# A change to a kernel

A Trainium2 kernel in raw Bass. Each change is traced through the code before it is run; then its result is given, and at the end why.

## The inputs

From the reference program:

~~~python
kernel_name = 'mk_recurrent_d2_jaxref_r8_d492d1'
~~~

The reference program's inputs, by name, type and shape:

~~~text
L0_attn_x: float32 [16, 256, 128]
L0_attn_A: float32 [64, 64]
L0_attn_Bw: float32 [64, 128]
L0_attn_Bb: float32 [64]
L0_attn_Cw: float32 [128, 64]
L0_attn_Cb: float32 [128]
L0_attn_Dw: float32 [128, 128]
L0_attn_Db: float32 [128]
L0_attn_W_ih: float32 [384, 128]
L0_attn_b_ih: float32 [384]
L0_attn_W_hh: float32 [384, 128]
L0_attn_b_hh: float32 [384]
L0_attn_proj_w: float32 [128, 128]
L0_attn_proj_b: float32 [128]
L0_attn_gate_w: float32 [2, 128]
L0_attn_gate_b: float32 [2]
L0_ffn_Wr: float32 [128, 8]
L0_ffn_W1: float32 [8, 128, 512]
L0_ffn_b1: float32 [8, 512]
L0_ffn_W2: float32 [8, 512, 128]
L0_ffn_b2: float32 [8, 128]
L1_attn_wq: float32 [1024, 128]
L1_attn_bq: float32 [1024]
L1_attn_wk: float32 [1024, 128]
L1_attn_bk: float32 [1024]
L1_attn_wv: float32 [1024, 128]
L1_attn_bv: float32 [1024]
L1_attn_wo: float32 [128, 1024]
L1_attn_bo: float32 [128]
L1_ffn_router_w: float32 [160, 128]
L1_ffn_expert_bias: float32 [160]
L1_ffn_w_gate: float32 [160, 64, 128]
L1_ffn_w_down: float32 [160, 128, 64]
L1_ffn_w_gate_shared: float32 [64, 128]
L1_ffn_w_down_shared: float32 [128, 64]
~~~

## The kernel

This version passes the check below. Parts that the changes do not touch are left out, as marked.

~~~python
from contextlib import ExitStack
import numpy as np
import concourse.bass as bass
from concourse import mybir
ALU = mybir.AluOpType
ACT = mybir.ActivationFunctionType
F32 = mybir.dt.float32
BF16 = mybir.dt.bfloat16
I32 = mybir.dt.int32
F32R = mybir.dt.float32r
U8 = mybir.dt.uint8
AX_X = mybir.AxisListType.X
P = 128
B, T = 16, 256
NTOK = B * T
NT = NTOK // P
NG = NTOK // 512
# ... lines 18 to 23 left out
STEPS_MOE = UNITS0 * E0 * 4
STEPS_BEFORE = 56
STEPS_ROUTING = 16
STEPS_RESIDENT = 0
EPS = 1e-5
HEADS, HD = 16, 64
PAIRS = HEADS // 2
E1, TOPK1, F1 = 160, 8, 64
SLOT_TILES = -(-(NTOK * TOPK1 // P + E1 // 2) // 8) * 8
SLOTS = SLOT_TILES * P
NBODY = SLOT_TILES // 8
HB = B // 2
BIG = 65536.0
class Count:
    def __init__(self, sem):
        self.sem, self.n = sem, 0
    def raised_by(self, ins):
        self.n += 1
        ins.then_inc(self.sem, 1)
        return self.n
def build(nc, x, gin_w, half_w, misc_w, cols, rows, b2, w1, b1, w2,
          attn_w, attn_cols, attn_rows, router, router_row, w_gate, w_down, shared_gate, shared_down,
          jcols, sel_w, iotas, out):
    with ExitStack() as ctx:
# ... lines 48 to 51 left out
        def sem(name):
            return ctx.enter_context(nc.semaphore(name))
        x_tok = sb("x_tok", [P, NT, P])
        xn_buf = sb("xn_buf", [P, NT * W0])
        xn_tok = xn_buf[:, 0:NT * P].rearrange("p (n d) -> p n d", d=P)
        xn_wide = xn_buf[:, :].rearrange("p (n d) -> p n d", d=W0)
        xn0, xn0_ids = xn_wide[:, :, 0:P], xn_wide[:, :, P:W0].bitcast(I32)
# ... lines 59 to 66 left out
        ident, upper, ones = misc[:, 0:128], misc[:, 128:256], misc[:, 256:384]
# ... lines 68 to 109 left out
        squares = gin[:, 3, :, :].rearrange("p b t -> p (b t)")
# ... lines 111 to 122 left out
        chosen = under("chosen", 0, [P, NT, E1], BF16)
        gate1 = sb("gate1", [P, E1 * F1])
        down_stack = ExitStack()
        down1 = down_stack.enter_context(nc.sbuf_tensor("down1", [P, E1 // 2, P], F32))
        down_stack.close()
        comb = sb("comb", [P, NT, E1])
        place = sb("place", [P, NT, E1])
# ... lines 130 to 141 left out
        place8 = sb("place8", [P, NT, TOPK1])
        slot = sb("slot", [P, NT, TOPK1], I32)
        w8 = sb("w8", [P, NT, TOPK1])
        top8 = sb("top8", [P, NT, TOPK1])
        pair_row = sb("pair_row", [1, 4 * P], U8)
        edge = sb("edge", [P, SLOT_TILES])
        iota = sb("iota", [P, P + E1 // 2])
        slot_iota, pair_iota = iota[:, 0:P], iota[:, P:P + E1 // 2]
# ... lines 150 to 155 left out
        rT = small[:, 0:E1]
        cnt_f, cnt_inc, cnt_even, first_odd = (small[:, E1 + E1 // 2 * k:E1 + E1 // 2 * (k + 1)] for k in range(4))
        sel_f = small[:, E1:E1 + 63]
        cnt_i = small[:, 3 * E1:3 * E1 + E1 // 2].bitcast(I32)
        rrow, offs = small[0:1, 4 * E1:5 * E1], small[:, 5 * E1:6 * E1]
        junk = small[:, 6 * E1:8 * E1].rearrange("p (k e) -> p k e", e=E1)
        par_row = small[:, 8 * E1:8 * E1 + 4 * P]
        bias_b = par_row[0:65, 0:E1 // 2].bitcast(BF16)
        bf = small[:, 8 * E1 + 4 * P:].bitcast(BF16)
        upper_b, ones_b, sel_b = bf[:, 0:P], bf[:, P:2 * P], bf[:, 2 * P:2 * P + 63]
        tile_tot, tiles_ahead = bf[0:65, 320:320 + E1], bf[0:65, 320 + E1:320 + E1 + NT]
# ... lines 167 to 185 left out
        slots_x = xn_tok[:, 0:16, :].rearrange("p (u h s) d -> p u h (s d)", u=2, h=2)
        slots_xT = sb("slots_xT", [P, 2, 512])
        hid = sb("hid", [P, 2, 512])
        staged = xn_tok[:, 16:32, :].rearrange("p (u h s) d -> p u h (s d)", u=2, h=2)
# ... lines 190 to 192 left out
        ps_up = [bank("ps_up0"), bank("ps_up1")]
# ... lines 194 to 196 left out
        ps_qk, ps_v, ps_s, ps_ctx, ps_o = ps_rec[0], ps_rec[1], ps_up, ps_t[0], ps_t[1]
        x_loaded = [sem(f"x_loaded{c}") for c in range(4)]
        consts_loaded = sem("consts_loaded")
# ... lines 200 to 210 left out
        gin_act = sem("gin_act")
        gin_dve = sem("gin_dve")
        biases_ready = sem("biases_ready")
        cleared = sem("cleared")
        logits_ready = sem("logits_ready")
        routed0 = sem("routed0")
        exps_ready = sem("exps_ready")
        ranks_ready = sem("ranks_ready")
        zeroed0 = sem("zeroed0")
        row_scaled = sem("row_scaled")
        sil_ready = sem("sil_ready")
        gated = sem("gated")
        scattered0 = [sem("scattered0_even"), sem("scattered0_odd")]
        gathered0 = [sem("rows0_gathered_even"), sem("rows0_gathered_odd")]
        rnn_ready = sem("rnn_ready")
        ssm_ready = sem("ssm_ready")
        r_done = sem("r_done")
        n_done = sem("n_done")
        zv_done = sem("zv_done")
        thr_ready = sem("thr_ready")
        thzv_ready = sem("thzv_ready")
        sumn_ready = sem("sumn_ready")
        cand_ready = sem("cand_ready")
        x0_in = sem("x0_in")
        x0_turned = sem("x0_turned")
# ... lines 236 to 246 left out
        acc_final = sem("acc_final")
# ... lines 248 to 250 left out
        x1_ready = sem("x1_ready")
        stored = sem("stored")
        table_ready = sem("table_ready")
        attn_loaded = sem("attn_loaded")
        gate_loaded = sem("gate_loaded")
        experts_loaded = sem("experts_loaded")
        probs1_mm = sem("probs1_mm")
        probs1_ready = sem("probs1_ready")
        chosen_ready = sem("chosen_ready")
        counts_mm = sem("counts_mm")
        tot_ready = sem("tot_ready")
        place_mm = sem("place_mm")
        offs_ready = sem("offs_ready")
        slots_ready = sem("slots_ready")
        scattered = [sem("scattered_even"), sem("scattered_odd")]
        zeroed = sem("zeroed")
        table_stored = sem("table_stored")
        table_loaded = sem("table_loaded")
        bias_split = sem("bias_split")
        top_found = sem("top_found")
        marked = sem("marked")
        place_read = sem("place_read")
        xb_ready = sem("xb_ready")
        wq_scaled = sem("wq_scaled")
        w_split = sem("w_split")
        xr_high = sem("xr_high")
        xr_ready = sem("xr_ready")
# ... lines 278 to 291 left out
        out_done = sem("out_done")
        o_evicted = sem("o_evicted")
        weights_done = sem("weights_done")
        acc1_used = sem("acc1_used")
        own_ready = [sem("own_ready0"), sem("own_ready1")]
        shared_mm = sem("shared_mm")
        shared_ready = sem("shared_ready")
        shared_y = sem("shared_y")
        y1_filled = sem("y1_filled")
        y1_part = sem("y1_part")
        y1_silu = sem("y1_silu")
        y1_done = sem("y1_done")
        gathered = [sem(f"gathered{i}") for i in range(16)]
        x_in = [[sem(f"x_in{h}_{u}") for u in range(2)] for h in range(2)]
        x_turned, xT_ready, up1_done, silu1_done, hT_ready, down1_done, y_out, y_stored = (
            [sem(f"{name}{h}") for h in range(2)] for name in
            ("x_turned", "xT_ready", "up1_done", "silu1_done", "hT_ready",
             "down1_done", "y_out", "y_stored"))
        recip_done = sem("recip_done")
        inverse_done = sem("inverse_done")
        staged_by_pool = [sem("staged_by_pool0"), sem("staged_by_pool1")]
        xs_dram = nc.dram_tensor("xs_dram", (SLOTS, P), F32, kind="Internal").ap()
        ys_dram = nc.dram_tensor("ys_dram", (SLOTS, P), F32, kind="Internal").ap()
        xs0_dram = nc.dram_tensor("xs0_dram", (SLOTS0 + 2 * NTOK, W0), F32, kind="Internal").ap()
        ys0_dram = nc.dram_tensor("ys0_dram", (1 + 2 * NTOK, P), F32, kind="Internal").ap()
# ... lines 317 to 319 left out
        def pair_of(engine, reg, s):
            word = engine.snap(reg, min_val=0, max_val=2 ** 31 - 1)
            return nc.s_assert_within((word // 256 ** s) % 128, 0, E1 // 2 - 1,
# ... lines 323 to 325 left out
        def _(sp):
# ... lines 327 to 332 left out
            sp.wait_ge(consts_loaded, 16 * 7)
            with sp.Fori(0, SLOTS0 // 1024) as i:
                sp.dma_start(xs0_dram[bass.ds(i * 1024, 1024), :].rearrange("(p r) d -> p (r d)", p=P), zeros[:, :]) \
                    .then_inc(zeroed0, 16)
            for i in range(2 * NTOK // 1024):
                sp.dma_start(ys0_dram[1 + i * 1024:1025 + i * 1024, :].rearrange("(p r) d -> p (r d)", p=P),
                             zeros[:, 0:1024]).then_inc(rows_cleared, 16)
            with sp.Fori(0, SLOTS // 1024) as i:
                sp.dma_start(xs_dram[bass.ds(i * 1024, 1024), :].rearrange("(p r) d -> p (r d)", p=P), zeros[:, 0:1024]) \
                    .then_inc(zeroed, 16)
            def load_unit(g):
                sp.dma_start(slots0_x[:, :, :], xs0_dram[bass.ds(g * 256, 256), :].rearrange("(s p) d -> p s d", p=P)) \
                    .then_inc(x0_in, 16)
            for k in range(2):
                sp.wait_ge(scattered0[k], 16 * NT)
            load_unit(0)
            with sp.Fori(0, UNITS0 * E0) as g:
                sp.wait_ge(x0_turned, g + 1)
                sp.wait_ge(ids_kept, g + 1)
                load_unit((g + 1) % (UNITS0 * E0))
            sp.wait_ge(y0_stored, 32 * UNITS0 * E0)
            for g in range(NG):
                for k, dst in enumerate((xn_tok, second)):
                    row = 1 + k * NTOK + 512 * g
                    if g:
                        sp.wait_ge(gathered0[k], 16 * g)
# ... lines 359 to 365 stand in the diff
            sp.wait_ge(zeroed, 16 * (SLOTS // 1024))
            for dst, src in ((aw[:, :, :], attn_w.rearrange("p (k n) -> p k n", k=4)),
                             (acols[:, :, :], attn_cols.rearrange("p (k n) -> p k n", k=2)),
                             (sg_w[:, :], shared_gate), (sd_w[:, :], shared_down),
                             (arows[:, :], attn_rows.partition_broadcast(P))):
                sp.dma_start(dst, src).then_inc(attn_loaded, 16)
            sp.wait_ge(table_ready, 2)
            sp.dma_start(pair_dram.rearrange("(p c) -> p c", p=P), tile_u8[:, :]).then_inc(table_stored, 16)
            sp.dma_start(par_dram.rearrange("(p c) -> p c", p=P), tile_edge[:, :]).then_inc(table_stored, 16)
# ... lines 375 to 377 left out
            def load_gate(c):
                cols_c = slice(E1 * F1 // 4 * c, E1 * F1 // 4 * (c + 1))
                sp.dma_start(gate1[:, cols_c], w_gate[:, cols_c]).then_inc(gate_loaded, 16)
            def load_down(c):
                sp.wait_ge(weights_done, (8 * c + 8) * TOPK1)
                for k in (10 * c, E1 // 4 + 10 * c):
# ... lines 384 to 393 left out
                    .then_inc(x_in[h][u], 16)
            def store_rows(it, h):
                sp.wait_ge(y_out[h], it + 2)
                sp.dma_start(ys_dram[bass.ds(it * 1024 + h * 512, 512), :].rearrange("(s p) d -> p s d", p=P),
                             slots_y[:, h, :].rearrange("p (s d) -> p s d", d=P)).then_inc(y_stored[h], 16)
            def expert_turn(it, u, stores=True):
                for h in range(2):
                    sp.wait_ge(x_turned[h], it + 1)
                    load_slots((it + 2) % NBODY, h, u)
                    if stores:
                        store_rows(it - 2, h)
            for k in range(2):
                sp.wait_ge(scattered[k], 16 * NT * TOPK1 // 2)
            for u in range(2):
                for h in range(2):
                    load_slots(u, h, u)
            load_down(3)
            for h in range(2):
                sp.sem_inc(y_stored[h], 16)
            for u in range(2):
                expert_turn(u, u, False)
            with sp.Fori(1, NBODY // 2) as i:
                for u in range(2):
                    expert_turn(i * 2 + u, u)
# ... lines 418 to 421 left out
            for g in range(NG):
                sp.wait_ge(y1_done, g + 2)
                sp.dma_start(outd[:, 4 * g:4 * g + 4, :], x_tok[:, 4 * g:4 * g + 4, :]).then_inc(stored, 16)
            sp.wait_ge(stored, 16 * NG)
# ... lines 426 to 431 left out
        def _(pool):
# ... lines 433 to 439 left out
            pool.wait_ge(xn_ready, 4)
            pool.wait_ge(cleared, 1)
            nc.gpsimd.memset(hist_s[64:128, :, :], 2.0).then_inc(cleared, 1)
            pool.wait_ge(cleared, 2)
            pool.wait_ge(routed0, 3)
            pool.wait_ge(zeroed0, 16 * (SLOTS0 // 1024))
            pool.wait_ge(rnn_ready, STEPS_RESIDENT + 1)
            for n in range(NT):
# ... lines 448 to 455 stand in the diff
                pool.wait_ge(x0_in, 16 * (g + 1))
                nc.gpsimd.tensor_copy(row_ids[:, g % 2, :, :], slots0_x[:, :, P:W0].bitcast(I32)).then_inc(ids_kept, 1)
            pool.wait_ge(rows_cleared, 16 * (2 * NTOK // 1024))
            pool.sem_inc(rows_sent, 1)
            keep_ids(0)
            for g in range(UNITS0 * E0):
                pool.wait_ge(y0_out, g + 2)
                pool.wait_ge(ids_kept, g + 1)
                for c in range(2):
                    k = (g % UNITS0 * 2 + c) // (CAP0 // P)
# ... lines 466 to 481 left out
            for g in range(NG):
                tok = slice(512 * g, 512 * g + 512)
                pool.wait_ge(sil_ready, g // 2 + 1)
                pool.wait_ge(y_used, g + 1)
                nc.gpsimd.tensor_tensor(sil[:, tok], sil[:, tok], s_all[:, tok], ALU.mult).then_inc(gated, 1)
                pool.wait_ge(gated, 4 + g + 1)
                nc.gpsimd.tensor_tensor(x_all[:, tok], x_all[:, tok], sil[:, tok], ALU.add).then_inc(x1_ready, 1)
            w_qk = aw[:, 0:2, :].rearrange("p k n -> p (k n)")
            pool.wait_ge(wq_scaled, 3)
            nc.gpsimd.tensor_tensor(w_low[:, :], w_qk, w_qk_high[0].bitcast(F32), ALU.subtract).then_inc(w_split, 1)
            pool.wait_ge(zeroed, 16 * (SLOTS // 1024))
            for n in range(NT):
                pool.wait_ge(slots_ready, n // 8 + 1)
# ... lines 495 to 502 stand in the diff
            def stage(it, h, u, waits=True):
                pool.reg_load(pool_word[h], words[0:1, bass.ds(it * 2 + h, 1)])
                if waits:
                    pool.wait_ge(up1_done[h], it - 1)
                for s in range(4):
                    nc.gpsimd.tensor_copy(staged[:, u, h, P * s:P * s + P],
                                          gate1[:, bass.ds(pair_of(pool, pool_word[h], s) * P, P)]) \
                        .then_inc(staged_by_pool[h], 1)
            for k in range(2):
                pool.wait_ge(scattered[k], 16 * NT * TOPK1 // 2)
            pool.wait_ge(gate_loaded, 16 * 4)
            pool.wait_ge(table_loaded, 32)
            for u in range(2):
                for h in range(2):
                    stage(u, h, u, False)
            with pool.Fori(1, NBODY // 2) as i:
                for u in range(2):
                    for h in range(2):
                        stage(i * 2 + u, h, u)
            for h in range(2):
                pool.wait_ge(y_stored[h], 16 * (NBODY + 1))
            for i in range(NT * TOPK1):
                if i < 8:
                    pool.wait_ge(shared_mm, i + 1)
                elif i < 16 and i % 2 == 0:
                    pool.wait_ge(tr_done, 2 * HB * PAIRS + (i - 8) // 2)
                if i >= 16:
                    pool.wait_ge(acc1_used, i - 15)
                    if i % 2 == 0:
                        pool.wait_ge(tr_done, 2 * HB * PAIRS + (i - 16) // 2)
                if i >= 3:
                    pool.wait_ge(gathered[(i - 3) % 16], 16 * ((i - 3) // 16 + 1))
                nc.gpsimd.indirect_dma_start(rows_g[:, i % 16, :], None, ys_dram,
                                             bass.IndirectOffsetOnAxis(
                                                 ap=slot[:, i // TOPK1, i % TOPK1:i % TOPK1 + 1], axis=0)) \
                    .then_inc(gathered[i % 16], 16)
        @block.scalar
        def _(act):
            act.dma_start(misc[:, :], misc_w).then_inc(consts_loaded, 16)
            act.dma_start(ginw[:, :], gin_w).then_inc(consts_loaded, 16)
            act.dma_start(halfw[:, :], half_w).then_inc(consts_loaded, 16)
            act.dma_start(cols_sb[:, :], cols).then_inc(consts_loaded, 16)
            act.dma_start(rows_sb[:, :], rows).then_inc(consts_loaded, 16)
            act.dma_start(b2_sb[:, :], b2.partition_broadcast(P)).then_inc(consts_loaded, 16)
            act.dma_start(b1_sb[:, :], b1).then_inc(consts_loaded, 16)
            def square(layer, scratch, c):
                act.wait_ge(centred, 4 * layer + c + 1)
                nc.scalar.activation(scratch[:, 1024 * c:1024 * c + 1024].rearrange("p (n d) -> p n d", d=P),
                                     (xn0, xn_tok)[layer][:, 8 * c:8 * c + 8, :],
                                     ACT.Square).then_inc(squared, 1)
# ... lines 553 to 560 left out
            def gin_out(g):
# ... lines 562 to 565 left out
                for k in range(2):
                    act.wait_ge(gin_mm, 4 * g + k + 1)
                    nc.scalar.activation(gin[:, k, 2 * g:2 * g + 2, :],
                                         ps_up[k][:, :].rearrange("p (b t) -> p b t", b=2),
                                         ACT.Identity, bias=gin_bias[:, k:k + 1]).then_inc(gin_act, 1)
            for c in range(4):
                square(0, scr2, c)
# ... lines 573 to 578 left out
            for g in (NG - 2, NG - 1):
# ... lines 580 to 594 left out
            def unit(e, g):
                for j, chunks in enumerate(((0,), (1, 2), (3,), ())):
                    step(STEPS_BEFORE + g * 4 + j)
                    for c in chunks:
# ... lines 599 to 601 left out
                        nc.scalar.activation(h_sb[:, c % 2, :], ps_up[c % 2][:, 0:256], ACT.Gelu,
                                             bias=b1_sb[:, bass.ds(e * 4 + c, 1)]).then_inc(gelu_ready, 1)
                rows_out(g + 1)
            act.wait_ge(consts_loaded, 16 * 7)
# ... lines 606 to 616 left out
            def early_scale(i):
                b, k = i // 2, i % 2
                act.wait_ge(y_ready, i + 1)
                nc.scalar.mul(gin[:, 1 + k, b, 0:P], ps_up[k][:, 0:P], gate[:, 2 * b, k:k + 1]) \
                    .then_inc(y_scaled, 1)
            for i in range(NT):
                step(T - NT + i)
                early_scale(i)
            for g in range(NG):
                act.wait_ge(y_ready, NT + g + 1)
                for n in (4 * g + 1, 4 * g + 3):
                    nc.scalar.mul(gin[:, 1, n // 2, P:T], ps_up[g % 2][:, P * (n // 2 % 2):P * (n // 2 % 2) + P],
                                  gate[:, n, 0:1]).then_inc(y_scaled, 1)
                if g < 4:
                    act.wait_ge(acc_final, 8 * g + 8)
# ... lines 632 to 641 stand in the diff
            act.wait_ge(attn_loaded, 16 * 5)
            nc.scalar.mul(acols[:, 0, :], acols[:, 0, :], HD ** -0.5).then_inc(wq_scaled, 1)
            nc.scalar.mul(aw[:, 0, :], aw[:, 0, :], HD ** -0.5).then_inc(wq_scaled, 1)
            def xnT_out(g):
                act.wait_ge(turned, NG + g + 1)
                nc.scalar.copy(xnT[:, 512 * g:512 * g + 512], ps_t[g % 2][:, :]).then_inc(xnT_ready, 1)
            xnT_out(0)
            for g in range(NG):
                if g + 1 < NG:
                    xnT_out(g + 1)
                for n in range(4 * g, 4 * g + 4):
                    act.wait_ge(probs1_mm, n + 1)
                    nc.scalar.activation(comb[:, n, :], ps_rec[n % 2][:, 0:E1], ACT.Sigmoid).then_inc(probs1_ready, 1)
            nc.scalar.activation(ln_std[:, 0:1], eps_col[:, :], ACT.Exp)
            def place_out(n):
                act.wait_ge(place_mm, n + 1)
                nc.scalar.copy(place[:, n, :], ps_y[:, n % 2, 0:E1]).then_inc(place_read, 1)
# ... lines 659 to 675 left out
            def gate_y1(m):
                act.wait_ge(acc1_used, m * 32)
                act.wait_ge(y1_done, m)
                nc.scalar.activation(th_y.rearrange("p (n d) -> p n d", d=P), xn_tok[:, bass.ds(m * 4 - 4, 4), :],
# ... lines 680 to 693 left out
            def attend(b, x, first):
                for j in range(PAIRS):
                    p = b * PAIRS + j
                    early = first and j == 0
# ... lines 698 to 702 left out
                    if not early:
                        rsums_out(p - 1, not (first and j == 1))
# ... lines 705 to 708 left out
                    if j == 2 and x and not first:
# ... lines 710 to 733 left out
            def silu(it, h):
                act.wait_ge(up1_done[h], it + 1)
                nc.scalar.activation(hid[:, h, :], ps_up[h][:, :], ACT.Silu).then_inc(silu1_done[h], 1)
# ... lines 737 to 752 left out
            for g in range(NG):
# ... lines 754 to 762 left out
            gate_y1(NG)
        @block.tensor
        def _(pe):
            pe.wait_ge(consts_loaded, 16 * 7)
            def turn(g, layer=0):
                pe.wait_ge(xn_ready, 4 * layer + g // 2 + 1)
                if g >= 2:
                    pe.wait_ge(xnT_ready, NG * layer + g - 1)
                for s in range(4):
                    last = nc.tensor.transpose(ps_t[g % 2][:, 128 * s:128 * s + 128], (xn0, xn_tok)[layer][:, 4 * g + s, :], ident)
                last.then_inc(turned, 1)
            turn(0)
            for g in range(NG):
                if g + 1 < NG:
                    turn(g + 1)
                pe.wait_ge(xnT_ready, g + 1)
                for k, dst in enumerate((ps_up[0][:, :], ps_up[1][:, :], ps_y[:, 0, :], ps_y[:, 1, :])):
# ... lines 780 to 788 left out
            def rank_sums(k):
                pe.wait_ge(routed0, 2)
                nc.tensor.matmul(ps_up[k][:, :], (ones, upper)[k], scr[:, 1024:1536], start=True, stop=True) \
                    .then_inc(ranks_ready, 1)
            warm_b = zeros[:, 0:1024].bitcast(BF16)
            def keep_warm(n):
                for _ in range(n):
                    nc.tensor.matmul(ps_y[:, 1, :], warm_b[:, 0:P], warm_b[:, 0:512], start=True, stop=True)
            def input_r(t):
                nc.tensor.matmul(ps_r[:, 0:16], ident, gin[:, 0, :, t], start=True, stop=False, skip_group_check=True)
            def input_zv(t):
                nc.tensor.matmul(ps_zv[:, 0:32], ident, gin[:, 1:3, :, t], start=True, stop=False,
                                 skip_group_check=True)
            def step(t, early=None, late=None):
                pe.wait_ge(rnn_ready, t + 1)
                nc.tensor.matmul(ps_r[:, 0:16], whr, hist_g[:, :, t], start=False, stop=True,
                                 skip_group_check=True).then_inc(r_done, 1)
                nc.tensor.matmul(ps_n[:, 0:16], whn, hist_g[:, :, t], start=True, stop=True).then_inc(n_done, 1)
                nc.tensor.matmul(ps_zv[:, 0:16], whz, hist_g[:, :, t], start=False, stop=False, skip_group_check=True)
                pe.wait_ge(ssm_ready, t + 1)
                nc.tensor.matmul(ps_zv[:, 16:32], aT, hist_s[:, :, t], start=False, stop=True,
                                 skip_group_check=True).then_inc(zv_done, 1)
# ... lines 811 to 832 left out
            def up(g, ep, wbuf, j):
# ... lines 834 to 838 left out
                nc.tensor.matmul(ps_up[j % 2][:, 0:256], w1_sb[:, wbuf, P * j:P * j + P], slots0_xT[:, :],
                                 start=True, stop=True).then_inc(up_ready, 1)
            def down(g, ep, wbuf, j):
# ... lines 842 to 845 left out
                for s in range(2):
                    last = nc.tensor.matmul(ps_y[:, 0, P * s:P * s + P], h_sb[:, j % 2, P * s:P * s + P],
                                            w2_sb[:, wbuf, j, :], start=(j == 0 and s == 0), stop=(j == 3),
                                            skip_group_check=True)
# ... lines 850 to 860 left out
            pe.wait_ge(gin_act, 2 * NG)
            pe.wait_ge(gin_dve, 2 * NG)
# ... lines 863 to 889 left out
            def rnn_part(b, h, dst):
                nc.tensor.matmul(dst, hist_g[:, b, 1 + P * h:1 + P * h + P], projT, start=True, stop=False)
                return nc.tensor.matmul(dst, ones, proj_bias, start=False, stop=True)
            def early_half(i):
# ... lines 894 to 896 left out
                (ssm_part, rnn_part)[k](b, 0, ps_up[k][:, 0:P]).then_inc(y_ready, 1)
# ... lines 898 to 904 left out
            for g in range(NG):
# ... lines 906 to 908 left out
                for k in range(2):
                    ssm_part(2 * g + k, 1, ps_up[g % 2][:, P * k:P * k + P])
                    last = rnn_part(2 * g + k, 1, ps_t[g % 2][:, P * k:P * k + P])
                last.then_inc(y_ready, 1)
            def logits(n):
                if n % 4 == 0:
                    pe.wait_ge(xnT_ready, NG + n // 4 + 1)
                if n >= 2:
                    pe.wait_ge(probs1_ready, n - 1)
                nc.tensor.matmul(ps_rec[n % 2][:, 0:E1], xnT[:, P * n:P * n + P], rT, start=True, stop=False)
                nc.tensor.matmul(ps_rec[n % 2][:, 0:E1], ones_b[0:65, :], bias_b[0:65, :], start=False, stop=True) \
                    .then_inc(probs1_mm, 1)
            turn(0, 1)
            pe.wait_ge(consts_loaded, 16 * 12)
            pe.wait_ge(bias_split, 1)
            for g in range(NG):
                if g + 1 < NG:
# ... lines 926 to 938 stand in the diff
                for k, (a_, b_) in enumerate(((0, 0), (0, 1), (1, 0))):
                    last = nc.tensor.matmul(dst, left[a_], right[b_], start=(k == 0), stop=(k == 2))
                return last
            def qk_mm(b, j, p, x):
                if not (isinstance(p, int) and p == 0):
                    pe.wait_ge(qk_ready, p + x)
                if j == 0:
                    pe.wait_ge(xr_ready, b + 1 + x)
# ... lines 947 to 960 left out
                last.then_inc(v_mm, 1)
            def place_mm_(n):
                dst = ps_y[:, n % 2, 0:E1]
                if n >= 2:
                    pe.wait_ge(place_read, n - 1)
                nc.tensor.matmul(dst, tiles_ahead[:, n:n + 1].to_broadcast([65, P]), tile_tot, start=True, stop=False)
                nc.tensor.matmul(dst, upper_b, chosen[:, n, :], start=False, stop=True).then_inc(place_mm, 1)
            pe.wait_ge(probs1_ready, NT)
# ... lines 969 to 975 stand in the diff
            pe.wait_ge(offs_ready, 1)
            for n in range(NT):
                place_mm_(n)
                if n == 11:
                    qk_mm(0, 1, 1, 0)
            pe.wait_ge(place_read, NT)
            def both_scores(j):
                for i in range(2):
# ... lines 984 to 1018 left out
            def project(p, j, b_out):
# ... lines 1020 to 1022 left out
                for i in range(2):
                    last = nc.tensor.matmul(ps_o[:, P * i:P * i + P], ctxT[:, P * i:P * i + P],
                                            aw[:, 3, P * j:P * j + P], start=(j == 0 and i == 0), stop=(j == PAIRS - 1),
                                            skip_group_check=True)
                last.then_inc(out_done, 1)
            def attend(b, x, first):
                for j in range(PAIRS):
                    p = b * PAIRS + j
                    early = first and j == 0
# ... lines 1032 to 1035 left out
                    if not (first and j < 2):
                        project(p - 2, (j - 2) % PAIRS, None if first else b)
                    v_mm_(b + (j + 1) // PAIRS, (j + 1) % PAIRS, p + 1, x)
                    if not early:
                        values(p - 1, (j - 1) % PAIRS, not (first and j == 1))
# ... lines 1041 to 1052 left out
            def up1(i, u, h):
# ... lines 1054 to 1056 left out
                for s in range(4):
                    last = nc.tensor.matmul(ps_up[h][:, P * s:P * s + P], staged[:, u, h, P * s:P * s + P],
# ... lines 1059 to 1114 left out
            for g in range(NG):
# ... lines 1116 to 1130 left out
            shared_down_mm(NG - 1)
            pe.wait_ge(shared_ready, NG)
            pe.wait_ge(y1_filled, NG)
            attend_half(HB, 1)
        @block.vector
        def _(dve):
            steps = Count(dve_done)
            def chain(ins):
                dve.wait_ge(dve_done, steps.raised_by(ins))
# ... lines 1140 to 1143 left out
            def centre(layer, c):
                s = slice(8 * c, 8 * c + 8)
                chain(V.tensor_reduce(ln_sum[:, s], x_tok[:, s, :], AX_X, ALU.add))
                chain(V.tensor_scalar(ln_mean[:, s], ln_sum[:, s], 1.0 / P, None, ALU.mult))
                V.tensor_tensor((xn0, xn_tok)[layer][:, s, :], x_tok[:, s, :], across(ln_mean[:, s], [P, 8, P]), ALU.subtract) \
                    .then_inc(centred, 1)
            def variance(c):
                s = slice(8 * c, 8 * c + 8)
                dve.wait_ge(squared, 4 + c + 1)
                red = V.tensor_reduce(ln_sq[:, s],
                                      squares[:, 1024 * c:1024 * c + 1024].rearrange("p (n d) -> p n d", d=P),
                                      AX_X, ALU.add)
                if c == 3:
                    red.then_inc(var_ready, 1)
            def scale_rows(layer):
                dve.wait_ge(std_ready, 4 + layer)
                chain(V.reciprocal(ln_rstd[:, :], ln_std[:, :]))
                for c in range(4):
                    s = slice(8 * c, 8 * c + 8)
                    V.tensor_tensor(xn_tok[:, s, :], xn_tok[:, s, :], across(ln_rstd[:, s], [P, 8, P]), ALU.mult) \
# ... lines 1164 to 1175 left out
            def gin_biases():
                dve.wait_ge(consts_loaded, 16 * 7)
# ... lines 1178 to 1192 left out
            for c in range(4):
                dve.wait_ge(x_loaded[c], 16)
                centre(0, c)
# ... lines 1196 to 1203 left out
            for g in (NG - 2, NG - 1):
# ... lines 1205 to 1215 left out
            V.tensor_tensor(lg, psl[:, :, 0:8], across(col[0], wide), ALU.subtract).then_inc(routed0, 1)
# ... lines 1217 to 1268 left out
            def scan_ranks():
                dve.wait_ge(ranks_ready, 1)
                chain(V.tensor_tensor_scan(a, keep, ps_up[0][:, :], 0.0, ALU.mult, ALU.add))
            def add_ranks():
                chain(V.tensor_tensor(a, a, ps_up[0][:, :], ALU.subtract))
                dve.wait_ge(ranks_ready, 2)
                chain(V.tensor_tensor(a, a, ps_up[1][:, :], ALU.add))
# ... lines 1276 to 1343 left out
            def sum_rows(n, group):
                for k in range(2):
                    dve.wait_ge(gathered0[k], 16 * (group + 1))
                V.tensor_scalar(xn_tok[:, n, :], xn_tok[:, n, :], w0[:, n, 0:1], None, ALU.mult).then_inc(row_scaled, 1)
                dve.wait_ge(row_scaled, n + 1)
                V.scalar_tensor_tensor(out=xn_tok[:, n, :], in0=second[:, n, :], scalar=w0[:, n, 1:2],
                                       in1=xn_tok[:, n, :], op0=ALU.mult, op1=ALU.add).then_inc(acc_final, 1)
            with dve.Fori((STEPS_BEFORE + STEPS_MOE) // 4, (T - NT) // 4) as u:
                for j in range(4):
                    step(u * 4 + j)
            with dve.Fori((T - NT) // 4, T // 4) as u:
                for j in range(4):
# ... lines 1356 to 1373 stand in the diff
                chain(V.tensor_copy(tiles_ahead[0:NT, 1:NT], upper[0:NT, 0:NT - 1]))
                for k in (32, 64):
                    chain(V.memset(tiles_ahead[k:k + 1, :], 1.0))
            for g in range(NG):
                for k in range(2):
                    b = 2 * g + k
                    dve.wait_ge(y_scaled, NT + b + 1)
                    last = V.scalar_tensor_tensor(out=gin[:, 2, b, P:T], in0=ps_t[g % 2][:, P * k:P * k + P],
# ... lines 1382 to 1409 stand in the diff
                                imm_value=-1.0).then_inc(marked, 1)
                if n % 8 == 7:
                    c = n // 8
                    dve.wait_ge(marked, n + 1)
                    V.tensor_scalar(chosen[:, 8 * c:8 * c + 8, :], place[:, 8 * c:8 * c + 8, :], 0.0, None, ALU.is_lt) \
                        .then_inc(chosen_ready, 1)
            for n in range(NT):
                dve.wait_ge(probs1_ready, n + 1)
# ... lines 1418 to 1422 left out
            V.tensor_tensor(xr[:, 1, :], xnT[:, 0:T], xr[:, 0, :].bitcast(F32), ALU.subtract).then_inc(xr_ready, 1)
            chain(V.memset(junk[:, 0, :], 1.0))
            dve.wait_ge(counts_mm, 1)
            by_pair = ps_up[0][:, 0:E1].rearrange("p (k a) -> p k a", a=2)
# ... lines 1427 to 1431 left out
            chain(V.tensor_tensor_scan(cnt_inc, junk[:, 0, 0:E1 // 2], cnt_f, 0.0, ALU.mult, ALU.add))
            dve.wait_ge(counts_mm, 2)
            V.tensor_copy(tile_tot[0:NT, :], ps_up[1][0:NT, 0:E1]).then_inc(tot_ready, 1)
            offs2 = offs.rearrange("p (k a) -> p k a", a=2)
            chain(V.tensor_tensor(cnt_f, cnt_inc, cnt_f, ALU.subtract))
# ... lines 1437 to 1439 left out
            chain(V.tensor_copy(bias_b, offs[0:65, :]))
            V.tensor_copy(tile_tot[32:33, :], bias_b[32:33, :])
            V.tensor_tensor(tile_tot[64:65, :], offs[64:65, :], bias_b[64:65, :], ALU.subtract).then_inc(offs_ready, 1)
# ... lines 1443 to 1454 left out
            def tile_table():
                dve.wait_ge(weights_done, 4 * TOPK1)
                for c in range(4):
                    chain(V.tensor_scalar(junk[:, c % 2, 0:E1 // 2], cnt_inc, jcol[:, c:c + 1], None, ALU.is_le))
                    last = V.tensor_reduce(tile_e[:, c:c + 1], junk[:, c % 2, 0:E1 // 2], AX_X, ALU.add)
                chain(last)
                chain(V.tensor_scalar(tile_e[:, :], tile_e[:, :], float(E1 // 2 - 1), None, ALU.min))
                V.tensor_copy(tile_u8[:, :], tile_e[:, :]).then_inc(table_ready, 1)
                for c in range(4):
                    last = V.scalar_tensor_tensor(out=junk[:, c % 2, 0:E1 // 2], in0=pair_iota, scalar=tile_e[:, c:c + 1],
                                                  in1=first_odd, op0=ALU.is_equal, op1=ALU.mult,
                                                  accum_out=tile_edge[:, c:c + 1])
                    chain(last)
                V.scalar_tensor_tensor(out=tile_edge[:, :], in0=jcol[:, :], scalar=-float(P), in1=tile_edge[:, :],
                                       op0=ALU.mult, op1=ALU.add).then_inc(table_ready, 1)
            def weights_of(n, k):
                if not (isinstance(n, int) and n == 0 and k < 2):
                    dve.wait_ge(weights_done, n * TOPK1 + k - 1)
                V.scalar_tensor_tensor(out=junk[:, k % 2, :], in0=place[:, n, :], scalar=place8[:, n, k:k + 1],
                                       in1=comb[:, n, :], op0=ALU.is_equal, op1=ALU.mult,
                                       accum_out=w8[:, n, k:k + 1]).then_inc(weights_done, 1)
            def add_row(m, t4, k):
                n = m * 4 + t4
                dve.wait_ge(gathered[(t4 % 2) * 8 + k], 16 * (m * 2 + t4 // 2 + 1))
                row = rows_g[:, (t4 % 2) * 8 + k, :]
                if k:
                    dve.wait_ge(acc1_used, m * 32 + t4 * 8 + k)
                V.scalar_tensor_tensor(out=xn_tok[:, n, :], in0=row, scalar=w8[:, n, k:k + 1],
                                       in1=xn_tok[:, n, :], op0=ALU.mult, op1=ALU.add).then_inc(acc1_used, 1)
            def output_part(m, k):
                q = bass.ds(m * 4 - 4, 4)
                th = th_y.rearrange("p (n d) -> p n d", d=P)
                if k == 0:
                    dve.wait_ge(y1_silu, m)
                    V.scalar_tensor_tensor(out=th, in0=th, scalar=1.0, in1=xn_tok[:, q, :],
                                           op0=ALU.add, op1=ALU.mult).then_inc(y1_part, 1)
                elif k == 1:
# ... lines 1492 to 1497 left out
            def inputs_low(b, x):
                dve.wait_ge(xr_high, b + 1 + x)
                V.tensor_tensor(xr[:, 1, :], xnT[:, bass.ds((b % B) * T, T)], xr[:, 0, :].bitcast(F32), ALU.subtract) \
                    .then_inc(xr_ready, 1)
            def qk_low(p, j, x):
                dve.wait_ge(qk_high, p + 1 + x)
                for k, dst in enumerate((qT, kT)):
                    last = V.scalar_tensor_tensor(out=dst[:, j % 2, 1, :], in0=ps_qk[:, T * k:T * k + T],
                                                  scalar=acols[:, k, j:j + 1], in1=dst[:, j % 2, 0, :].bitcast(F32),
                                                  op0=ALU.add, op1=ALU.subtract)
# ... lines 1508 to 1539 left out
            def attend(b, x, first):
                for j in range(PAIRS):
                    p = b * PAIRS + j
                    early = first and j == 0
                    if not (first and j < 2):
                        normalise(p - 2)
                    values_out(p, j, x, not (first and j < 2))
                    if j == 2 and not first:
# ... lines 1548 to 1559 left out
                    if x and not first and 3 <= j <= 5:
# ... lines 1561 to 1581 left out
            dve.wait_ge(weights_done, NT * TOPK1)
            chain(V.tensor_scalar(ln_sum[:, :], ln_sum[:, :], 1e-9, None, ALU.add))
            chain(V.reciprocal(ln_mean[:, :], ln_sum[:, :]))
            chain(V.tensor_tensor(w8[:, :, :], w8[:, :, :], across(ln_mean[:, :], [P, NT, TOPK1]), ALU.mult))
# ... lines 1586 to 1621 left out
            for g in range(NG):
                dve.wait_ge(shared_y, g + 1)
                V.tensor_copy(xn_tok[:, 4 * g:4 * g + 4, :], ps_t[g % 2][:, :].rearrange("p (n d) -> p n d", d=P)) \
# ... lines 1625 to 1629 left out
            dve.wait_ge(y1_filled, NG)
# ... lines 1631 to 1633 left out
            for k in range(3):
                output_part(NG, k)
def kernel(**inputs):
    import concourse.bacc as _bacc
    from concourse.bass_utils import run_bass_kernel_spmd as _run
    I = {k: np.asarray(v) for k, v in inputs.items()}
# ... lines 1640 to 1654 left out
    misc = np.concatenate([np.eye(P, dtype=f), np.triu(np.ones((P, P), f)), np.ones((P, P), f),
# ... lines 1656 to 1663 left out
    arrays = {
# ... lines 1665 to 1673 left out
        "w_down": I["L1_ffn_w_down"].reshape(E1 // 2, 2, P, F1).transpose(1, 3, 0, 2).reshape(P, -1),
        "shared_gate": I["L1_ffn_w_gate_shared"].T, "shared_down": I["L1_ffn_w_down_shared"].T,
        "jcols": np.arange(4 * P, dtype=f).reshape(P, 4), "sel_w": np.tile(np.eye(63, dtype=f)[31], (P, 1)),
        "iotas": np.concatenate([np.arange(P, dtype=f)[None] * np.where(np.arange(P) < F1, 1, -1).astype(f)[:, None],
                                 np.tile(np.arange(E1 // 2, dtype=f)[None], (P, 1))], 1),
# ... lines 1679 to 1687 left out
~~~

## The check

Each version is built for the chip and then run in the instruction-level simulator with its race detector on. The run must end, and the outputs must be finite and agree with the reference within bounds. A version can fail by a data race, a semaphore race, a deadlock, NaN or inf, wrong values, a read of memory that it has not written, or a refusal by the build. The simulator fills memory that was never written with NaN and refuses most reads of bytes that still belong to an earlier tile. The race detector takes semaphore waits and drains, with what follows from them, as order. Queue order serves between TensorE's matmuls and transposes, except in the row-tile case below; on another engine it does not order a compute instruction's write after an earlier compute instruction's read, whatever the distance. It also counts as data races, when nothing orders them, two engines on one PSUM bank and 32-partition quadrant, reads included; two matmuls from different row tiles of one tiling mode into one bank and quadrant; and two Pool instructions in which different Q7 cores both read or both write the same 16 partitions, the cores being counted from each operand's start partition. A wait on an engine's compute instruction covers its earlier compute instructions. Most reads of SBUF or PSUM bytes last written under another tensor's name are refused, padding included.

## Change 1, to the kernel above

~~~diff
--- before.py
+++ after.py
@@ -359,7 +359,7 @@
                     sp.dma_start(dst[:, 4 * g:4 * g + 4, :],
                                  ys0_dram[row:row + 512, :].rearrange("(n p) d -> p n d", p=P)).then_inc(gathered0[k], 16)
             sp.wait_ge(x0_in, 16 * (UNITS0 * E0 + 1))
-            sp.wait_ge(acc_final, NT)
+            sp.wait_ge(acc_final, 20)
             for dst, src in ((rT, router), (rrow, router_row), (jcol[:, :], jcols), (sel_f, sel_w), (iota[:, :], iotas)):
                 sp.dma_start(dst, src).then_inc(consts_loaded, 16)
             sp.wait_ge(y_ready, NT + NG)
@@ -448,8 +448,8 @@
                 if n >= 4:
                     pool.wait_ge(rnn_ready, STEPS_ROUTING + n * 6 // 5 - 2)
                 for k in range(2):
-                    if n:
-                        pool.wait_ge(scattered0[k], 16 * n)
+                    if n >= 2:
+                        pool.wait_ge(scattered0[k], 16 * (n - 1))
                     nc.gpsimd.indirect_dma_start(xs0_dram, bass.IndirectOffsetOnAxis(ap=slot_to[:, n, k:k + 1], axis=0),
                                                  xn_wide[:, n, :], None).then_inc(scattered0[k], 16)
             def keep_ids(g):
@@ -495,8 +495,8 @@
                 for k in range(TOPK1):
                     if n and k % 2 == 0:
                         pool.wait_ge(tr_done, (n * TOPK1 + k) // 2 - 3)
-                    if n or k >= 2:
-                        pool.wait_ge(scattered[k % 2], 16 * (n * (TOPK1 // 2) + k // 2))
+                    if n or k >= 4:
+                        pool.wait_ge(scattered[k % 2], 16 * (n * (TOPK1 // 2) + k // 2 - 1))
                     nc.gpsimd.indirect_dma_start(xs_dram, bass.IndirectOffsetOnAxis(ap=slot[:, n, k:k + 1], axis=0),
                                                  xn_tok[:, n, :], None).then_inc(scattered[k % 2], 16)
             pool_word = [pool.alloc_register(f"pool_word{h}") for h in range(2)]
@@ -632,10 +632,8 @@
                     nc.scalar.activation(sil[:, 1024 * g:1024 * g + 1024],
                                          xn_tok[:, 8 * g:8 * g + 8, :].rearrange("p n d -> p (n d)"), ACT.Tanh,
                                          scale=0.5).then_inc(silu_th, 1)
-                if g in (4, 6):
-                    square(1, squares, g // 2 - 2)
             nc.scalar.activation(ln_std[:, 0:1], eps_col[:, :], ACT.Sqrt)
-            for c in range(2, 4):
+            for c in range(4):
                 square(1, squares, c)
             deviation(1)
             nc.scalar.activation(top8[:, 0, 0:1], eps_col[:, :], ACT.Sigmoid)
@@ -926,13 +924,14 @@
                     turn(g + 1, 1)
                 for n in range(4 * g, 4 * g + 4):
                     logits(n)
-            for n in range(NT):
-                if n % 8 == 0:
-                    pe.wait_ge(chosen_ready, n // 8 + 1)
-                total = nc.tensor.matmul(ps_up[0][:, 0:E1], ones_b, chosen[:, n, :], start=(n == 0), stop=(n == NT - 1),
-                                         skip_group_check=True)
-                tiles = nc.tensor.matmul(ps_up[1][0:NT, 0:E1], sel_b[:, 31 - n:63 - n], chosen[:, n, :],
-                                         start=(n == 0), stop=(n == NT - 1), skip_group_check=True)
+            for first, end in ((0, 24), (24, NT)):
+                pe.wait_ge(chosen_ready, end // 8)
+                for n in range(first, end):
+                    total = nc.tensor.matmul(ps_up[0][:, 0:E1], ones_b, chosen[:, n, :], start=(n == 0), stop=(n == NT - 1),
+                                             skip_group_check=True)
+                for n in range(first, end):
+                    tiles = nc.tensor.matmul(ps_up[1][0:NT, 0:E1], sel_b[:, 31 - n:63 - n], chosen[:, n, :],
+                                             start=(n == 0), stop=(n == NT - 1), skip_group_check=True)
             total.then_inc(counts_mm, 1)
             tiles.then_inc(counts_mm, 1)
             def three_passes(dst, left, right):
@@ -969,7 +968,7 @@
             pe.wait_ge(w_split, 1)
             qk_mm(0, 0, 0, 0)
             v_mm_(0, 0, 0, 0)
-            for _ in range(12):
+            for _ in range(6):
                 nc.tensor.matmul(ps_t[1][:, 0:3 * E1], ones_b, chosen[:, 0:3, :].rearrange("p n e -> p (n e)"),
                                  start=True, stop=True)
             pe.wait_ge(tot_ready, 1)
@@ -1356,18 +1355,18 @@
                     step(u * 4 + j)
                     sum_rows((u - (T - NT) // 4) * 4 + j, u - (T - NT) // 4)
             part_b = tile_tot[0:1, :]
-            def small_matrices():
-                dve.wait_ge(consts_loaded, 16 * 12)
+            dve.wait_ge(consts_loaded, 16 * 12)
+            chain(V.tensor_copy(ones_b, ones))
+            chain(V.memset(bias_b, 0.0))
+            for k in range(3):
+                chain(V.tensor_copy(part_b, rrow))
+                last = V.tensor_copy(bias_b[32 * k:32 * k + 1, :], part_b)
+                if k < 2:
+                    chain(V.tensor_tensor(rrow, rrow, part_b, ALU.subtract))
+            last.then_inc(bias_split, 1)
+            def rank_matrices():
                 chain(V.scalar_tensor_tensor(out=upper_b, in0=ident, scalar=BIG - 1.0, in1=upper, op0=ALU.mult, op1=ALU.add))
-                chain(V.tensor_copy(ones_b, ones))
-                chain(V.tensor_copy(sel_b, sel_f))
-                chain(V.memset(bias_b, 0.0))
-                for k in range(3):
-                    chain(V.tensor_copy(part_b, rrow))
-                    last = V.tensor_copy(bias_b[32 * k:32 * k + 1, :], part_b)
-                    if k < 2:
-                        chain(V.tensor_tensor(rrow, rrow, part_b, ALU.subtract))
-                last.then_inc(bias_split, 1)
+                V.tensor_copy(sel_b, sel_f)
                 dve.wait_ge(bias_split, 1)
                 chain(V.memset(tile_tot, 0.0))
                 chain(V.memset(tiles_ahead, 0.0))
@@ -1382,28 +1381,23 @@
                                                   scalar=gate[:, 2 * b + 1, 1:2], in1=gin[:, 1, b, P:T],
                                                   op0=ALU.mult, op1=ALU.add)
                 last.then_inc(y_used, 1)
-                if g == 1:
-                    small_matrices()
                 if g % 2 == 0:
                     q = slice(512 * g, 512 * g + 1024)
                     dve.wait_ge(silu_th, g // 2 + 1)
                     V.scalar_tensor_tensor(out=sil[:, q], in0=sil[:, q], scalar=1.0,
                                            in1=xn_tok[:, :, :].rearrange("p n d -> p (n d)")[:, q],
                                            op0=ALU.add, op1=ALU.mult).then_inc(sil_ready, 1)
-                elif g >= 3:
-                    dve.wait_ge(sil_ready, g // 2)
-                    dve.wait_ge(x1_ready, g - 1)
-                    centre(1, g // 2 - 1)
-                    if g >= 5:
-                        variance(g // 2 - 2)
             dve.wait_ge(sil_ready, NG // 2)
-            dve.wait_ge(x1_ready, NG)
-            centre(1, 3)
-            variance(2)
+            for c in range(4):
+                dve.wait_ge(x1_ready, 2 * c + 2)
+                centre(1, c)
+                if c:
+                    variance(c - 1)
             variance(3)
             scale_rows(1)
             dve.wait_ge(wq_scaled, 2)
             V.tensor_copy(w_qk_high[0], aw[:, 0:2, :].rearrange("p k n -> p (k n)")).then_inc(wq_scaled, 1)
+            rank_matrices()
             def mark(n):
                 dve.wait_ge(top_found, n + 1)
                 V.match_replace(out=place[:, n, :], in_to_replace=top8[:, n, :], in_values=comb[:, n, :],
~~~

### Trace

**Step 1. The diff, hunk by hunk.**
- SP: the wait before the five loads of `rT`, `rrow`, `jcol`, `sel_f`, `iota` drops from `acc_final` 32 to 20.
- Pool, first scatter: the wait on `scattered0[k]` goes from `16 * n` (n >= 1) to `16 * (n - 1)` (n >= 2). Target `xs0_dram`.
- Pool, second scatter: the wait on `scattered[k % 2]` is lowered by 16 and starts at k = 4. Target `xs_dram`.
- ACT: `square(1, squares, 0)` and `(…, 1)` leave the g loop and run after it.
- PE counts: chunks 0..23 and 24..31, with all `total` matmuls (`ps_up[0]`) before the `tiles` matmuls (`ps_up[1]`) of a chunk. `chosen_ready` 3, then 4.
- PE warm-up into `ps_t[1]`: 12 becomes 6.
- DVE: `ones_b`, `bias_b`, `part_b`, `rrow` work moves ahead of the g loop. `upper_b`, `sel_b`, `tile_tot`, `tiles_ahead` work moves to `rank_matrices()` after `scale_rows(1)`.
- DVE: `centre(1, c)` and `variance` all move behind the g loop.

**Step 2. SP wait at 20.** Does a load land on rows of `second` still to be read? `sum_rows(n)` reads `second[:, n, :]` and raises `acc_final` once per n, so 20 covers rows 0..19, 10240 bytes per partition. `small` needs 8*160 + 512 + 256 = 2048 fp32, 8192 bytes. At the start of `second` it would cover rows 0..15 and be safe. The lines that place `small`, `jcol` and `second` are left out, so this stays undecided. The count 12 on `consts_loaded` is right: seven plus five loads.

**Step 3. First scatter, by hand.** Semaphore `scattered0[0]`, k = 0.
- n = 0: no scatter wait. DMA 0 is issued and will add 16.
- n = 1: before the change the Pool waited for 16 here. Now `if n >= 2` is false and `rnn_ready` is awaited only from n = 4. DMA 1 is issued with DMA 0 possibly still in flight, on the same semaphore.
- n = 2: `pool.wait_ge(scattered0[k], 16 * (n - 1))`, i.e. 16. Which increments can satisfy it? Up to 32 may arrive, 16 from each DMA.
- n = 17: wait for 256, with 17 DMAs issued that can total 272. The same question arises.
- n = 31: wait for 480, with 31 issued that can total 496.

Does queue order make the first 16 belong to DMA 0? The Trainium skill's page "DMA: Bandwidth & Descriptors" says that the participating engines finish independently, each with its own +1, and that with two DMAs in flight on one semaphore a wait for the earlier one can pass on the later one's early completions. It asks for one semaphore per in-flight slot. On SWDGE all 16 engines post a +1, so 9 from DMA 0 and 7 from DMA 1 meet the wait at n = 2. Issue from one Pool queue closes nothing.

Does another wait before n = 2 order the two? The `zeroed0`, `routed0`, `rnn_ready` and `xn_ready` waits all stand before the loop. The k = 1 wait is on `scattered0[1]` and also starts only at n = 2, after the k = 0 wait. Nothing closes it: a wait that different increments can meet.

**Step 4. Is this form used elsewhere in the passing code?** `gathered0[k]` is waited at `16 * g` before issue g, so one DMA is in flight. The final gathers use sixteen semaphores `gathered[i % 16]`, with a wait on gather i-3 before issue i, so each semaphore holds one DMA. `zeroed0`, `attn_loaded` and the seven first `consts_loaded` loads are awaited at their full totals. The printed intermediate waits therefore sit on full sums, unlike the new ones.

**Step 5. Second scatter.** At n = 0, k = 0 and k = 2 both go to `scattered[0]`, now without a wait between them. At k = 4 the wait is 16*(0 + 2 - 1) = 16 with 32 outstanding. At n = 1, k = 0 it is 16*(4 + 0 - 1) = 48 with four issued, 64. `tr_done` concerns TensorE progress and is no DMA completion. It is the same flaw. The final waits, `16 * NT` and `16 * NT * TOPK1 // 2`, are full totals and remain sound.

**Step 6. Does deeper overlap also harm data?** The sources `xn_wide[:, n]` and `xn_tok[:, n]` are only read. Two scatters, k = 0 and k = 1, were already in flight towards `xs0_dram` before, and slots are meant to be unique. Nothing separate is found here.

**Step 7. ACT and DVE reorder.** Removed waits: `sil_ready` g//2 and `x1_ready` g-1. The new code waits `sil_ready` 4, then `x1_ready` 2c+2. `centre(1, c)` reads rows 8c..8c+7, groups 2c and 2c+1; for c = 0 that needs 2, for c = 3 it needs 8. These match. It writes `xn_tok`, whose Tanh readers are covered by `silu_th` 4 and whose DVE reader by `sil_ready` 4. `variance(c - 1)` waits `squared` 4+c, raised by `square(1, squares, c - 1)`, which needs only `centred` 4+c. The ACT g loop needs none of the moved DVE work, so no cycle appears.

**Step 8. Split of the small matrices.** `bias_split` follows chained writes of `ones_b` and `bias_b`, so `logits` is covered. `sel_b` is unchained, yet the next `chain` and then `chosen_ready` cover it before TensorE reads it. `upper_b`, `tile_tot` and `tiles_ahead` are ready before `offs_ready`. `part_b` lies in `tile_tot`; `dve.wait_ge(bias_split, 1)` precedes its memset. `sel_f` is still intact, since `cnt_f` is written later. The `rrow` subtraction is chained as before.

**Step 9. PE counts.** `ps_up[0]` and `ps_up[1]` are separate banks, each with one start at n = 0 and one stop at n = 31. n = 23 needs `chosen_ready` 3, n = 31 needs 4. `total` and `tiles` are the last of each set. The sums are unchanged. Six warm-up matmuls write data that nothing here shows as consumed.

**Step 10. Weighing.** The moved vector work and the counts trace clean, and the placement of `small` is undecided. The scatter waits are the definite fault, and do not depend on timing for their ambiguity: from n = 2 of the first scatter, two DMAs may feed the semaphore whose intermediate value is awaited. That point also comes before the relaxed SP loads. The forecast is a semaphore race on `scattered0`, with `scattered` following the same pattern.

Verdict before the run: it fails with a semaphore race (chance of passing: 13 in 100).

### Result

The version failed with a semaphore race.

~~~text
SemaphoreRace: Pool (I-352) waits for semaphore $130 scattered0_even >= 16, which can be met by Pool (I-340) (incremented it to 16) and also by Pool (I-346) (incremented it to 32): on hardware the wait may pass after either.
~~~

## Trying a fix

Step 3 found this: I-340 and I-346 are scatters n = 0 and 1 at k = 0, and I-352 is n = 2 waiting for 16. Step 5 covers `scattered`. Four lanes shared by both loops let each wait count one lane's finished DMAs, without new semaphores.

~~~diff
--- before.py
+++ after.py
@@ -264,4 +264,5 @@
         slots_ready = sem("slots_ready")
         scattered = [sem("scattered_even"), sem("scattered_odd")]
+        lanes = scattered0 + scattered
         zeroed = sem("zeroed")
         table_stored = sem("table_stored")
@@ -344,6 +345,6 @@
                 sp.dma_start(slots0_x[:, :, :], xs0_dram[bass.ds(g * 256, 256), :].rearrange("(s p) d -> p s d", p=P)) \
                     .then_inc(x0_in, 16)
-            for k in range(2):
-                sp.wait_ge(scattered0[k], 16 * NT)
+            for lane in lanes:
+                sp.wait_ge(lane, 16 * (NT // 2))
             load_unit(0)
             with sp.Fori(0, UNITS0 * E0) as g:
@@ -403,6 +404,6 @@
                     if stores:
                         store_rows(it - 2, h)
-            for k in range(2):
-                sp.wait_ge(scattered[k], 16 * NT * TOPK1 // 2)
+            for lane in lanes:
+                sp.wait_ge(lane, 16 * (NT // 2 + NT * TOPK1 // 4))
             for u in range(2):
                 for h in range(2):
@@ -450,7 +451,7 @@
                 for k in range(2):
                     if n >= 2:
-                        pool.wait_ge(scattered0[k], 16 * (n - 1))
+                        pool.wait_ge(lanes[n % 2 * 2 + k], 16 * (n // 2))
                     nc.gpsimd.indirect_dma_start(xs0_dram, bass.IndirectOffsetOnAxis(ap=slot_to[:, n, k:k + 1], axis=0),
-                                                 xn_wide[:, n, :], None).then_inc(scattered0[k], 16)
+                                                 xn_wide[:, n, :], None).then_inc(lanes[n % 2 * 2 + k], 16)
             def keep_ids(g):
                 pool.wait_ge(x0_in, 16 * (g + 1))
@@ -496,8 +497,7 @@
                     if n and k % 2 == 0:
                         pool.wait_ge(tr_done, (n * TOPK1 + k) // 2 - 3)
-                    if n or k >= 4:
-                        pool.wait_ge(scattered[k % 2], 16 * (n * (TOPK1 // 2) + k // 2 - 1))
+                    pool.wait_ge(lanes[k % 4], 16 * (NT // 2 + n * (TOPK1 // 4) + k // 4))
                     nc.gpsimd.indirect_dma_start(xs_dram, bass.IndirectOffsetOnAxis(ap=slot[:, n, k:k + 1], axis=0),
-                                                 xn_tok[:, n, :], None).then_inc(scattered[k % 2], 16)
+                                                 xn_tok[:, n, :], None).then_inc(lanes[k % 4], 16)
             pool_word = [pool.alloc_register(f"pool_word{h}") for h in range(2)]
             def stage(it, h, u, waits=True):
@@ -509,6 +509,6 @@
                                           gate1[:, bass.ds(pair_of(pool, pool_word[h], s) * P, P)]) \
                         .then_inc(staged_by_pool[h], 1)
-            for k in range(2):
-                pool.wait_ge(scattered[k], 16 * NT * TOPK1 // 2)
+            for lane in lanes:
+                pool.wait_ge(lane, 16 * (NT // 2 + NT * TOPK1 // 4))
             pool.wait_ge(gate_loaded, 16 * 4)
             pool.wait_ge(table_loaded, 32)
~~~

Each lane ends the first loop at 256 and the second at 1280, and every DMA is issued only after its lane's earlier total is reached, so no wait has two sources. Up to four scatters stay in flight, as the change intended. The risks are a wait on the old totals in a left-out line, which could deadlock, and the undecided placement of `small` behind the SP wait at 20. Chance of passing: 69 in 100.

The patched version passed the check.

The run confirms that the race on `scattered0_even` is gone and that the lane totals 256 and 1280 hold together, with no deadlock from a left-out wait. The patched version was not run on a chip. The patch cures the fault: each wait still covers the scatter that change 1 meant, four scatters stay in flight, and nothing is given up. No run tested the second loop's hunks alone, so they are not proven singly.

## Why change 1 failed

The Trainium skill's page "DMA: Bandwidth & Descriptors" gives the rule: an intermediate value of a semaphore shared by two DMAs in flight does not tell which has landed. Before change 1, the wait `16 * n` before issue n left one DMA in flight per semaphore.

On a chip (not run) the wait could pass with DMA 0 unfinished. It only throttles issue: readers of `xs0_dram` follow the full total `16 * NT`, so the printed lines show no wrong data. Whether extra DMAs in flight strain the Pool's descriptor rings is not settled.

The trace in hindsight. The forecast was right. Step 3 decided it. Its later counts hold: 256 against 272 at n = 17, 480 against 496 at n = 31. Step 5's 16 against 32 and 48 against 64 also hold. Step 2 rested on left-out placements of `small`, `jcol` and `second`. The patched version leaves the SP wait of 20 and the moved vector work untouched and passed, so the checker found no fault there.

To carry over. When a change lets a second DMA start on a semaphore before the first is awaited, compare each intermediate wait with all increments that can arrive before it passes. Each increment beyond the count must be ordered after the wait or after the increments that the wait counts. Where one is not, wait for the full total or give each in-flight DMA its own semaphore.
